# A change to a kernel

A Trainium2 kernel in raw Bass for eight cores. Each change is traced through the code before it is run; then its result is given, and at the end why.

## The inputs

The reference program's inputs, by name, type and shape, before any split over the cores:

~~~text
x: float32 [64, 64, 112, 112]
L0_conv_weight: float32 [64, 64]
L0_conv_bias: float32 [64]
L0_conv_offsets: int32 [64, 2]
L1_conv_weights: float32 [64, 8]
~~~

## The kernel

This version passes the check below.

~~~python
from contextlib import ExitStack
import concourse.bass as bass
from concourse import mybir
import numpy as np
CORES = 8
P = 128
C = 64
BATCH, H, W = 64, 112, 112
IMAGES = BATCH // CORES
HALVES = P // C
IMAGE = C * H * W
SHARE = IMAGES * IMAGE
NORM_GROUPS = 32
MEMBERS = P // NORM_GROUPS
PAD = 3
HALO = -(-(PAD * W + PAD) // 64) * 64
BANK = 512
PAIRS = IMAGES // 2
PLANE = H * W
PIECE = 4 * W
PIECES = PLANE // PIECE
GROUP_PIECES = 2
GROUP = GROUP_PIECES * PIECE
GROUPS = PLANE // GROUP
CHUNK_GROUPS = 2
CHUNK = CHUNK_GROUPS * GROUP
CHUNK_PIECES = CHUNK // PIECE
CHUNK_ROWS = CHUNK // W
CHUNKS = PLANE // CHUNK
SQUARES = CHUNKS + 1
PAIR_BUFS = 3
L0_SLOTS, L1_SLOTS = 2, 2
FIRST_SLOTS = L0_SLOTS + L1_SLOTS
LOW, HIGH = slice(0, C), slice(C, P)
DUOS_AFTER = [(0,) * 7, (0, 0, 1, 1, 1, 1, 1), (1,) * 7, (1,) * 7]
STATS_AFTER = [(0, 0, 0, 4, 0, 0, 4, 0, 4, 0, 4, 0, 4, 0), (1, 2, 2, 3, 2, 3, 3, 3, 3, 3, 3, 0, 0, 0),
               (0, 0, 1, 2, 2, 2, 3, 3, 3, 4, 4, 4, 0, 0), (0,) * 14]
STATS_END = [None] + [max(g for g in range(GROUPS) if pieces[g]) for pieces in STATS_AFTER[1:-1]] + [None]
GROUPS_BY_SCALAR = [(1, 3, 5, 7, 9, 11, 13), (1, 3, 7, 11), (3, 7, 11), ()]
GATHER_AFTER = [4, 5, 4, 4]
STORES_AHEAD = 2
EPS = 1e-5
SKIPPED = float(1 << 25)
assert PLANE % CHUNK == 0 and PIECE <= BANK and IMAGES * IMAGE + 2 * HALO < 1 << 24
assert all(sum(pieces) == PIECES for pieces in STATS_AFTER[1:-1])
assert CHUNK_GROUPS == 2 and sum(sum(duos) for duos in DUOS_AFTER) == (PAIRS - 1) * CHUNKS - 2
TAPS = 8
TAP_STRIDE = TAPS // 2
TAP_COLUMNS = P + (TAPS - 1) * HALVES
IDENTITY, SAME_GROUP, FIRST_TAP = 0, P, 2 * P
PARITY = FIRST_TAP + TAP_COLUMNS
ROW_LIMIT = PARITY + HALVES
SIGNS = ROW_LIMIT + HALVES
W0_ROW = SIGNS + MEMBERS - 1
W1_ROW = W0_ROW + C
BIAS = W1_ROW + TAPS
PARAMETERS = BIAS + 1
PLAIN_STATS, SWAPPED_STATS, PLAIN_MEAN, SWAPPED_MEAN, GROUP_BIAS = 0, 4, 8, 9, 10
def build(nc, x, offsets, parameters, out):
    f32, i32 = mybir.dt.float32, mybir.dt.int32
    ALU, ACT, AX = mybir.AluOpType, mybir.ActivationFunctionType, mybir.AxisListType.X
    x_pairs = x[HALO:HALO + SHARE].rearrange("(n p f) -> n p f", n=PAIRS, p=P)
    x_elements = x.rearrange("(n o) -> n o", o=1)
    out_pairs = out.rearrange("b c h w -> (b c h w)").rearrange("(n p f) -> n p f", n=PAIRS, p=P)
    channel_offsets = offsets.rearrange("(c h) d -> c h d", h=HALVES)[:, 0, :]
    channel_parameters = parameters.rearrange("(c h) d -> c h d", h=HALVES)[:, 0, :]
    with ExitStack() as ctx:
        def sb(name, shape, dt=f32):
            return ctx.enter_context(nc.sbuf_tensor(name, shape, dt))
        def sem(name):
            return ctx.enter_context(nc.semaphore(name))
        pairs = [sb(f"pairs{b}", [P, PLANE]) for b in range(PAIR_BUFS)]
        shifted = [sb(f"shifted{j}", [P, CHUNK]) for j in range(CHUNKS)]
        square_out = sb("square_out", [P, CHUNK], mybir.dt.bfloat16)
        params = sb("params", [P, PARAMETERS])
        identity = sb("identity", [P, C])
        group_mean = sb("group_mean", [P, C])
        group_share = sb("group_share", [P, C])
        w0_unmoved = sb("w0_unmoved", [P, C])
        w0_moved = sb("w0_moved", [P, C])
        w1_blocks = sb("w1_blocks", [P, C])
        w0_plain = sb("w0_plain", [P, 2, C])
        w0_swapped = sb("w0_swapped", [P, 2, C])
        w1_scaled = sb("w1_scaled", [P, 2, C])
        bias0 = sb("bias0", [P, 2, 1])
        bias_and_mean = sb("bias_and_mean", [P, 1])
        bias1 = sb("bias1", [P, 2, 2])
        shift_guess = sb("shift_guess", [P, 2, 1])
        group_bias = sb("group_bias", [P, 1])
        bn = sb("bn", [P, PIECES, 6])
        moments = sb("moments", [P, 3])
        x1_sums = sb("x1_sums", [P, 2, 2, GROUPS])
        x1_totals = sb("x1_totals", [P, 2])
        x_stats = sb("x_stats", [P, 2, 2, 3])
        x1_stats = sb("x1_stats", [P, 3])
        x_small = sb("x_small", [P, 6, 2])
        x1_small = sb("x1_small", [P, 6])
        offs = sb("offs", [P, 2], i32)
        offs_f = sb("offs_f", [P, 2])
        flat_shift = sb("flat_shift", [P, 1])
        unmoved = sb("unmoved", [P, 1])
        to_other = sb("to_other", [P, 1])
        gather_shift = sb("gather_shift", [P, 1])
        start = sb("start", [P, CHUNKS], i32)
        index = sb("index", [P, PAIRS, CHUNKS], i32)
        col_mask = sb("col_mask", [P, 2, PAD], i32)
        row_mask = sb("row_mask", [P, 2, PAD], i32)
        w1_diagonals = pairs[PAIR_BUFS - 1][:, 0:TAPS * C].rearrange("p (j c) -> p j c", j=TAPS)
        slots = [ctx.enter_context(nc.psum_tensor(f"slot{s}", [P, GROUP_PIECES, BANK], f32)) for s in range(L0_SLOTS)]
        l1_slots = [ctx.enter_context(nc.psum_tensor(f"l1_slot{s}", [P, GROUP_PIECES, BANK], f32))
                    for s in range(L1_SLOTS)]
        params_loaded, offsets_loaded = sem("params_loaded"), sem("offsets_loaded")
        matrices_ready, w1_spread, w1_placed = sem("matrices_ready"), sem("w1_spread"), sem("w1_placed")
        w1_taken = sem("w1_taken")
        starts_ready, index_ready, shifted_cleared = sem("starts_ready"), sem("index_ready"), sem("shifted_cleared")
        x_loaded = [[sem(f"x_loaded{b}_{j}") for j in range(CHUNKS)] for b in range(PAIR_BUFS)]
        stored = [[sem(f"stored{b}_{j}") for j in range(CHUNKS)] for b in range(PAIR_BUFS)]
        gathered = [sem(f"gathered{j}") for j in range(CHUNKS)]
        edges_fixed = sem("edges_fixed")
        x_summed, l0_filled, l1_filled = sem("x_summed"), sem("l0_filled"), sem("l1_filled")
        l0_added, l1_evacuated, l1_added = sem("l0_added"), sem("l1_evacuated"), sem("l1_added")
        l0_evacuated = sem("l0_evacuated")
        squares_summed = sem("squares_summed")
        moments_ready, plain_stats, stats_ready = sem("moments_ready"), sem("plain_stats"), sem("stats_ready")
        plain_mean = sem("plain_mean")
        variance_ready, root_ready = sem("variance_ready"), sem("root_ready")
        weights_ready, mean_ready, bias_ready = sem("weights_ready"), sem("mean_ready"), sem("bias_ready")
        dve_step = sem("dve_step")
        def column(at):
            return params[:, at:at + 1]
        bias_in = column(BIAS)
        def swapped(g):
            return g // CHUNK_GROUPS % 2 == 1 or g == GROUPS - 1
        def stores_of(j):
            return sum(1 + swapped(g) for g in {2 * j + (j == CHUNKS - 1), 2 * j})
        def pair(n):
            return pairs[n % PAIR_BUFS]
        def pair_uses(n):
            return n // PAIR_BUFS + 1
        def chunk_span(j):
            return slice(j * CHUNK, (j + 1) * CHUNK)
        def pieces_of(t, g):
            return t[:, g * GROUP:(g + 1) * GROUP].rearrange("p (b c) -> p b c", b=GROUP_PIECES)
        def shifted_pieces(g):
            return pieces_of(shifted[g // CHUNK_GROUPS], g % CHUNK_GROUPS)
        def slot_number(t):
            return t % FIRST_SLOTS if t < GROUPS else t % L0_SLOTS
        def slot_of(t):
            return (slots + l1_slots)[slot_number(t)][:, :, 0:PIECE]
        def by_scalar(t):
            return t % GROUPS in GROUPS_BY_SCALAR[t // GROUPS]
        def wait_l0_out(engine, t):
            scalars = sum(by_scalar(u) for u in range(t + 1))
            engine.wait_ge(l0_added, t + 1 - scalars)
            if scalars:
                engine.wait_ge(l0_evacuated, scalars)
        chains = [("x", 0)]
        for n in range(1, PAIRS):
            chains += [("x", n), ("x1", n - 1)]
        chains.append(("x1", PAIRS - 1))
        def x_chain(n):
            return chains.index(("x", n))
        def x1_chain(n):
            return chains.index(("x1", n))
        TOTAL = PAIRS * GROUPS
        duo_after, first = {}, 0
        for n in range(1, PAIRS):
            for i in range(CHUNKS):
                if DUOS_AFTER[n][i]:
                    duo_after[n, 2 * i] = first
                    first += 1
        leftover, last = range(first, TOTAL // 2 - CHUNKS), range(TOTAL // 2 - CHUNKS, TOTAL // 2)
        def duo_groups(d):
            n, i = divmod(d, CHUNKS)
            first_group = n * GROUPS + (4 * (i // 2) + i % 2 if i < CHUNKS - 1 else GROUPS - 2)
            return first_group, first_group + (2 if i < CHUNKS - 1 else 1)
        def x_turns(n):
            return [("stats", x_chain(n)), ("mean", x_chain(n))]
        turns = x_turns(0) + x_turns(1)
        for n in range(1, PAIRS):
            for g in range(GROUPS):
                if g == 2:
                    turns.append(("stats", x1_chain(n - 1)))
                if g == 4:
                    turns.append(("mean", x1_chain(n - 1)))
                if STATS_END[n] and g == STATS_END[n] + 2:
                    turns.append(("stats", x_chain(n + 1)))
                if (n, g) in duo_after:
                    turns += [("group", t) for t in duo_groups(duo_after[n, g])]
            if STATS_END[n]:
                turns.append(("mean", x_chain(n + 1)))
        for d in leftover:
            turns += [("group", t) for t in duo_groups(d)]
            if d == leftover[0]:
                turns.append(("stats", x1_chain(PAIRS - 1)))
        turns.append(("mean", x1_chain(PAIRS - 1)))
        in_l0_slots = {t: i % L0_SLOTS for i, t in enumerate(t for d in last[1::2] for t in duo_groups(d))}
        turns += [("group", t) for d in last[::2] for t in duo_groups(d)]
        l1_order = [t for kind, t in turns if kind == "group" and t // GROUPS < PAIRS - 1]
        l1_order += [t for d in last for t in duo_groups(d)]
        place = {t: q for q, t in enumerate(l1_order)}
        def taken_by_vector(t):
            at = [n for (n, g), d in duo_after.items() if t in duo_groups(d)]
            return swapped(t % GROUPS) and (t >= TOTAL - GROUPS or at == [PAIRS - 1])
        def wait_l1_out(engine, t):
            by_vector = taken_by_vector(t)
            count = sum(taken_by_vector(u) == by_vector for u in l1_order[:place[t] + 1])
            engine.wait_ge(l1_added if by_vector else l1_evacuated, count)
        def wait_turn(engine, turn):
            at = turns.index(turn)
            if at < L1_SLOTS:
                return
            if at < 2 * L1_SLOTS:
                wait_l0_out(engine, GROUPS - 1)
                return
            kind, number = turns[at - L1_SLOTS]
            if kind == "group":
                wait_l1_out(engine, number)
            else:
                engine.wait_ge(variance_ready if kind == "stats" else bias_ready, number + 1)
        def turn_slot(turn):
            return l1_slots[turns.index(turn) % L1_SLOTS]
        def l1_slot_of(t):
            return (slots[in_l0_slots[t]] if t in in_l0_slots else turn_slot(("group", t)))[:, :, 0:PIECE]
        def stats_bank(kind, number):
            return turn_slot((kind, number))[:, 0, :]
        def piece_of(n, g, k):
            return pieces_of(pair(n), g)[:, k, :]
        block = ctx.enter_context(nc.Block())
        @block.sync
        def _(sp):
            def load(n, j):
                if n >= PAIR_BUFS:
                    sp.wait_ge(stored[n % PAIR_BUFS][j], 16 * stores_of(j) * pair_uses(n - PAIR_BUFS))
                elif n == PAIR_BUFS - 1 and j == 0:
                    sp.wait_ge(w1_placed, 1)
                sp.dma_start(pair(n)[:, chunk_span(j)], x_pairs[n, :, chunk_span(j)]) \
                    .then_inc(x_loaded[n % PAIR_BUFS][j], 16)
            def store_groups(n, first, end, done):
                span = slice(first * GROUP, end * GROUP)
                if not swapped(first):
                    sp.dma_start(out_pairs[n, :, span], pair(n)[:, span]).then_inc(done, 16)
                else:
                    sp.dma_start(out_pairs[n, LOW, span], pair(n)[HIGH, span]).then_inc(done, 16)
                    sp.dma_start(out_pairs[n, HIGH, span], pair(n)[LOW, span]).then_inc(done, 16)
            def store(n, j):
                for t in (n * GROUPS + 2 * j, n * GROUPS + 2 * j + 1):
                    wait_l1_out(sp, t)
                done = stored[n % PAIR_BUFS][j]
                if swapped(2 * j) == swapped(2 * j + 1):
                    store_groups(n, 2 * j, 2 * j + 2, done)
                else:
                    for g in (2 * j, 2 * j + 1):
                        store_groups(n, g, g + 1, done)
            for rows in (LOW, HIGH):
                sp.dma_start(params[rows, :], channel_parameters).then_inc(params_loaded, 16)
            for n in range(PAIR_BUFS):
                if n > 0:
                    sp.wait_ge(gathered[0 if n == 1 else CHUNKS - 1], 16)
                for j in range(CHUNKS):
                    load(n, j)
            for n in range(PAIR_BUFS, PAIRS):
                for j in range(CHUNKS + STORES_AHEAD):
                    if j < CHUNKS:
                        store(n - PAIR_BUFS, j)
                    if j >= STORES_AHEAD:
                        load(n, j - STORES_AHEAD)
            for n in range(PAIRS - PAIR_BUFS, PAIRS):
                for j in range(CHUNKS):
                    store(n, j)
            for b in range(PAIR_BUFS):
                for j in range(CHUNKS):
                    sp.wait_ge(stored[b][j], 16 * stores_of(j) * len(range(b, PAIRS, PAIR_BUFS)))
        @block.gpsimd
        def _(pool):
            nc.gpsimd.iota(start[:], [[CHUNK, CHUNKS]], base=HALO, channel_multiplier=PLANE).then_inc(starts_ready, 1)
            for j in range(CHUNKS):
                nc.gpsimd.memset(shifted[j][:], 0.0).then_inc(shifted_cleared, 1)
            pool.wait_ge(matrices_ready, 1)
            for j in range(TAPS):
                nc.gpsimd.tensor_scalar(w1_diagonals[:, j, :], identity[:], column(W1_ROW + j), 1.0,
                                        ALU.mult, ALU.mult).then_inc(w1_spread, 1)
            pool.wait_ge(shifted_cleared, CHUNKS)
            for n in range(PAIRS):
                pool.wait_ge(index_ready, n + 1)
                pool.wait_ge(x_loaded[n % PAIR_BUFS][GATHER_AFTER[n]], 16 * pair_uses(n))
                for j in range(CHUNKS):
                    if n > 0:
                        pool.wait_ge(l0_filled, (n - 1) * GROUPS + (j + 1) * CHUNK_GROUPS)
                    nc.gpsimd.indirect_dma_start(
                        shifted[j][:], None, x_elements,
                        bass.IndirectOffsetOnAxis(ap=index[:, n, j:j + 1], axis=0),
                        bounds_check=SHARE + 2 * HALO - 1, oob_is_err=False).then_inc(gathered[j], 16)
        @block.scalar
        def _(act):
            squares = 0
            def square(n, first, end):
                nonlocal squares
                wait_l0_out(act, n * GROUPS + end - 1)
                if squares > 0:
                    act.wait_ge(squares_summed, squares)
                at = squares % SQUARES
                nc.scalar.activation(square_out[:, 0:(end - first) * GROUP], pair(n)[:, first * GROUP:end * GROUP],
                                     ACT.Square, bias=shift_guess[:, n % 2, :],
                                     accum_out=x1_sums[:, n % 2, 1, at:at + 1]).then_inc(squares_summed, 1)
                squares += 1
            def layer1(t):
                n, g = divmod(t, GROUPS)
                if g == 0:
                    act.wait_ge(bias_ready, x1_chain(n) + 1)
                act.wait_ge(l1_filled, place[t] + 1)
                side = int(swapped(g))
                nc.scalar.activation(pieces_of(pair(n), g), l1_slot_of(t), ACT.Identity,
                                     bias=bias1[:, n % 2, side:side + 1]).then_inc(l1_evacuated, 1)
            def layer0(t):
                n, g = divmod(t, GROUPS)
                act.wait_ge(bias_ready, x_chain(n) + 1)
                act.wait_ge(l0_filled, t + 1)
                nc.scalar.activation(pieces_of(pair(n), g), slot_of(t), ACT.Identity, bias=bias0[:, n % 2, :],
                                     accum_out=x1_sums[:, n % 2, 0, g:g + 1]).then_inc(l0_evacuated, 1)
            def duo(d):
                for t in duo_groups(d):
                    if not taken_by_vector(t):
                        layer1(t)
            def x_root(n):
                act.wait_ge(variance_ready, x_chain(n) + 1)
                nc.scalar.activation(x_small[:, 2, :], x_small[:, 1, :], ACT.Sqrt).then_inc(root_ready, 1)
            def x1_root(n):
                act.wait_ge(variance_ready, x1_chain(n) + 1)
                nc.scalar.activation(x1_small[:, 2:3], x1_small[:, 1:2], ACT.Sqrt).then_inc(root_ready, 1)
            for rows in (LOW, HIGH):
                act.dma_start(offs[rows, :], channel_offsets).then_inc(offsets_loaded, 16)
            act.wait_ge(w1_placed, 1)
            nc.scalar.activation(w1_blocks[:], slots[0][:, 0, 0:C], ACT.Identity).then_inc(w1_taken, 1)
            x_root(0)
            for n in range(PAIRS):
                for g in range(GROUPS):
                    if n == 0 and by_scalar(g):
                        layer0(g)
                    if g == 2 and n > 0:
                        x1_root(n - 1)
                    if STATS_END[n] and g == STATS_END[n] + 2:
                        x_root(n + 1)
                    if g == 0 and n > 1:
                        square(n - 1, GROUPS - 1, GROUPS)
                    elif g == GROUPS - 1:
                        square(n, g - 1, g)
                    elif g > 0 and g % CHUNK_GROUPS == 0:
                        square(n, g - CHUNK_GROUPS, g)
                    at, side = g - g % 2, g % 2
                    if (n, at) in duo_after:
                        t = duo_groups(duo_after[n, at])[side]
                        if not taken_by_vector(t):
                            layer1(t)
                    if n > 0 and by_scalar(n * GROUPS + g):
                        layer0(n * GROUPS + g)
                if n == 0:
                    square(0, GROUPS - 1, GROUPS)
                    x_root(1)
            square(PAIRS - 1, GROUPS - 1, GROUPS)
            for d in leftover:
                if d == leftover[-1]:
                    x1_root(PAIRS - 1)
                duo(d)
            for d in last:
                duo(d)
        @block.vector
        def _(dve):
            steps = 0
            def then(ins):
                nonlocal steps
                steps += 1
                ins.then_inc(dve_step, 1)
                dve.wait_ge(dve_step, steps)
            V = nc.vector
            V.memset(to_other[LOW, :], float(C * PLANE))
            V.memset(to_other[HIGH, :], -float(C * PLANE))
            V.memset(x1_sums[:, :, 1, SQUARES:], 0.0)
            dve.wait_ge(offsets_loaded, 32)
            then(V.tensor_copy(offs_f[:], offs[:]))
            then(V.scalar_tensor_tensor(flat_shift[:], offs_f[:, 0:1], float(W), offs_f[:, 1:2], ALU.mult, ALU.add))
            then(V.tensor_scalar(unmoved[:], flat_shift[:], 0.0, None, ALU.is_equal))
            then(V.scalar_tensor_tensor(gather_shift[:], unmoved[:], SKIPPED, flat_shift[:], ALU.mult, ALU.add))
            then(V.tensor_tensor(gather_shift[:], gather_shift[:], to_other[:], ALU.add))
            dve.wait_ge(starts_ready, 1)
            for n in range(PAIRS):
                V.tensor_scalar(index[:, n, :], start[:], gather_shift[:], float(n * HALVES * IMAGE),
                                ALU.add, ALU.add).then_inc(index_ready, 1)
            dve.wait_ge(params_loaded, 32)
            V.tensor_scalar(identity[:], params[:, IDENTITY:IDENTITY + P:HALVES], 1.0, None, ALU.mult)
            V.tensor_scalar(group_mean[:], params[:, SAME_GROUP:SAME_GROUP + P:HALVES], 1 / HALVES, None, ALU.mult)
            V.tensor_scalar(group_share[:], params[:, SAME_GROUP:SAME_GROUP + P:HALVES], 1 / (HALVES * PLANE), None,
                            ALU.mult).then_inc(matrices_ready, 1)
            for side in range(2):
                for k in range(PAD):
                    past, op = ((0.0, ALU.is_lt), (float(PAD - 1), ALU.is_gt))[side]
                    V.tensor_scalar(row_mask[:, side, k:k + 1], offs_f[:, 0:1], float(k), past, ALU.add, op)
                    V.tensor_scalar(col_mask[:, side, k:k + 1], offs_f[:, 1:2], float(k), past, ALU.add, op)
            w0_rows = params[:, W0_ROW:W0_ROW + C]
            then(V.tensor_scalar(w0_unmoved[:], w0_rows, unmoved[:], None, ALU.mult))
            then(V.tensor_tensor(w0_moved[:], w0_rows, w0_unmoved[:], ALU.subtract))
            def piece_stats(n, k):
                if k % CHUNK_PIECES == 0:
                    dve.wait_ge(x_loaded[n % PAIR_BUFS][k // CHUNK_PIECES], 16 * pair_uses(n))
                return V.bn_stats(bn[:, k, :], pair(n)[:, k * PIECE:(k + 1) * PIECE])
            def x_moments():
                then(V.bn_aggr(moments[:, 0:2], bn[:].rearrange("p k s -> p (k s)")))
                V.tensor_scalar(moments[:, 2:3], column(SIGNS), moments[:, 0:1], None, ALU.mult) \
                    .then_inc(moments_ready, 1)
            def next_pieces(n, first, end):
                for k in range(first, end):
                    ins = piece_stats(n, k)
                    if k == PIECES - 1:
                        then(ins)
                        x_moments()
            def x_variance(n):
                stats = x_stats[:, n % 2, :, :]
                dve.wait_ge(stats_ready, x_chain(n) + 1)
                bank = stats_bank("stats", x_chain(n))
                V.tensor_copy(stats[:, 0, :], bank[:, PLAIN_STATS:PLAIN_STATS + 3])
                then(V.tensor_copy(stats[:, 1, :], bank[:, SWAPPED_STATS:SWAPPED_STATS + 3]))
                V.scalar_tensor_tensor(shift_guess[:, n % 2, :], stats[:, 0, 0:1], -1.0, group_bias[:],
                                       ALU.mult, ALU.subtract)
                V.tensor_tensor(bias_and_mean[:], bias_in, stats[:, 0, 0:1], ALU.add)
                then(V.tensor_tensor(x_small[:, 0, :], stats[:, :, 2], stats[:, :, 2], ALU.mult))
                V.scalar_tensor_tensor(x_small[:, 1, :], x_small[:, 0, :], EPS, stats[:, :, 1], ALU.add, ALU.add) \
                    .then_inc(variance_ready, 1)
            def x_weights(n):
                s = x_small
                dve.wait_ge(root_ready, x_chain(n) + 1)
                then(V.reciprocal(s[:, 0, :], s[:, 2, :]))
                then(V.tensor_tensor(s[:, 3, :], s[:, 0, :], s[:, 1, :], ALU.mult))
                then(V.scalar_tensor_tensor(s[:, 4, :], s[:, 3, :], -0.5, s[:, 0, :], ALU.mult, ALU.mult))
                then(V.scalar_tensor_tensor(s[:, 5, :], s[:, 4, :], 1.5, s[:, 0, :], ALU.add, ALU.mult))
                V.scalar_tensor_tensor(w0_plain[:, n % 2, :], w0_unmoved[:], s[:, 5, 0:1], identity[:],
                                       ALU.mult, ALU.add)
                V.tensor_scalar(w0_swapped[:, n % 2, :], w0_moved[:], s[:, 5, 1:2], None, ALU.mult) \
                    .then_inc(weights_ready, 1)
            def x_bias(n):
                dve.wait_ge(mean_ready, x_chain(n) + 1)
                bank = stats_bank("mean", x_chain(n))
                V.tensor_tensor(bias0[:, n % 2, :], bias_and_mean[:], bank[:, PLAIN_MEAN:PLAIN_MEAN + 1],
                                ALU.subtract).then_inc(bias_ready, 1)
                dve.wait_ge(bias_ready, x_chain(n) + 1)
            def x1_moments(n):
                dve.wait_ge(squares_summed, (n + 1) * SQUARES)
                V.reduce_sum(x1_totals[:], x1_sums[:, n % 2, :, :], AX).then_inc(moments_ready, 1)
            def x1_variance(n):
                s = x1_small
                dve.wait_ge(stats_ready, x1_chain(n) + 1)
                bank = stats_bank("stats", x1_chain(n))
                V.tensor_copy(x1_stats[:, 2:3], bank[:, SWAPPED_STATS:SWAPPED_STATS + 1])
                then(V.tensor_copy(x1_stats[:, 0:2], bank[:, PLAIN_STATS:PLAIN_STATS + 2]))
                then(V.tensor_tensor(s[:, 0:1], x1_stats[:, 0:1], shift_guess[:, n % 2, :], ALU.add))
                then(V.scalar_tensor_tensor(s[:, 4:5], s[:, 0:1], s[:, 0:1], x1_stats[:, 1:2],
                                            ALU.mult, ALU.subtract))
                V.tensor_scalar(s[:, 1:2], s[:, 4:5], -1.0, EPS, ALU.mult, ALU.add).then_inc(variance_ready, 1)
            def x1_weights(n):
                s = x1_small
                dve.wait_ge(root_ready, x1_chain(n) + 1)
                then(V.reciprocal(s[:, 0:1], s[:, 2:3]))
                then(V.scalar_tensor_tensor(s[:, 3:4], s[:, 0:1], s[:, 1:2], s[:, 0:1], ALU.mult, ALU.mult))
                then(V.tensor_scalar(s[:, 4:5], s[:, 3:4], -0.5, 1.5, ALU.mult, ALU.add))
                then(V.tensor_tensor(s[:, 5:6], s[:, 0:1], s[:, 4:5], ALU.mult))
                V.scalar_tensor_tensor(w1_scaled[:, n % 2, :], w1_blocks[:], s[:, 5:6], identity[:],
                                       ALU.mult, ALU.add).then_inc(weights_ready, 1)
            def x1_bias(n):
                dve.wait_ge(mean_ready, x1_chain(n) + 1)
                bank = stats_bank("mean", x1_chain(n))
                V.tensor_tensor(bias1[:, n % 2, 0:1], x1_stats[:, 0:1], bank[:, PLAIN_MEAN:PLAIN_MEAN + 1],
                                ALU.subtract)
                V.tensor_tensor(bias1[:, n % 2, 1:2], x1_stats[:, 2:3], bank[:, SWAPPED_MEAN:SWAPPED_MEAN + 1],
                                ALU.subtract).then_inc(bias_ready, 1)
            def edge(n, j):
                dve.wait_ge(gathered[j], 16 * (n + 1))
                mean = x_stats[:, n % 2, 1, 0:1].unsqueeze(2)
                for side, at in ((0, 0), (1, CHUNKS - 1)):
                    if j == at:
                        first = side * (CHUNK - PAD * W)
                        outer = shifted[j][:, first:first + PAD * W].rearrange("p (h w) -> p h w", w=W)
                        then(V.copy_predicated(outer, row_mask[:, side, :].unsqueeze(2).to_broadcast([P, PAD, W]),
                                               mean.to_broadcast([P, PAD, W])))
                columns = bass.AP(tensor=shifted[j], offset=0,
                                  ap=[[CHUNK, P], [W, CHUNK_ROWS], [W - PAD, 2], [1, PAD]])
                V.copy_predicated(
                    columns, col_mask[:].unsqueeze(1).to_broadcast([P, CHUNK_ROWS, 2, PAD]),
                    mean.unsqueeze(3).to_broadcast([P, CHUNK_ROWS, 2, PAD])).then_inc(edges_fixed, 1)
            def layer0(n, g):
                t = n * GROUPS + g
                dve.wait_ge(l0_filled, t + 1)
                V.tensor_scalar(pieces_of(pair(n), g), slot_of(t), bias0[:, n % 2, :], None,
                                ALU.add, ALU.add, accum_out=x1_sums[:, n % 2, 0, g:g + 1]).then_inc(l0_added, 1)
            def swapped_group(t):
                n, g = divmod(t, GROUPS)
                dve.wait_ge(l1_filled, place[t] + 1)
                V.tensor_scalar(pieces_of(pair(n), g), l1_slot_of(t), bias1[:, n % 2, 1:2], None,
                                ALU.add).then_inc(l1_added, 1)
            for k in range(PIECES):
                ins = piece_stats(0, k)
            then(ins)
            x_moments()
            dve.wait_ge(stats_ready, 1)
            then(V.tensor_copy(group_bias[:], stats_bank("stats", 0)[:, GROUP_BIAS:GROUP_BIAS + 1]))
            x_variance(0)
            x_weights(0)
            edge(0, 0)
            x_bias(0)
            edge(0, 1)
            for n in range(PAIRS):
                has_next = n + 1 < PAIRS
                taken = 0
                for g in range(GROUPS):
                    if g % 2 == 1 and (n, g - 1) in duo_after:
                        t = duo_groups(duo_after[n, g - 1])[1]
                        if taken_by_vector(t):
                            dve.wait_ge(bias_ready, x1_chain(t // GROUPS) + 1)
                            swapped_group(t)
                    if not by_scalar(n * GROUPS + g):
                        layer0(n, g)
                    if g % CHUNK_GROUPS == 0 and 2 <= g // CHUNK_GROUPS + 2 < CHUNKS:
                        edge(n, g // CHUNK_GROUPS + 2)
                    if n > 0:
                        if g == 0:
                            x1_moments(n - 1)
                        if g == 1:
                            x1_variance(n - 1)
                        if g == 2:
                            x1_weights(n - 1)
                        if g == 3:
                            x1_bias(n - 1)
                    if has_next:
                        next_pieces(n + 1, taken, taken + STATS_AFTER[n][g])
                        taken += STATS_AFTER[n][g]
                        if STATS_END[n]:
                            if g == STATS_END[n] + 1:
                                x_variance(n + 1)
                            if g == STATS_END[n] + 2:
                                x_weights(n + 1)
                                edge(n + 1, 0)
                if n == 0:
                    next_pieces(1, taken, PIECES)
                    x_variance(1)
                    dve.wait_ge(w1_taken, 1)
                    x_weights(1)
                    edge(1, 0)
                if has_next:
                    x_bias(n + 1)
                    edge(n + 1, 1)
            x1_moments(PAIRS - 1)
            x1_variance(PAIRS - 1)
            x1_weights(PAIRS - 1)
            x1_bias(PAIRS - 1)
            dve.wait_ge(bias_ready, x1_chain(PAIRS - 1) + 1)
            for d in last:
                swapped_group(duo_groups(d)[1])
        @block.tensor
        def _(pe):
            beside = None
            def from_shifted(t, k):
                n, g = divmod(t, GROUPS)
                if k == 0:
                    if g % CHUNK_GROUPS == 0:
                        pe.wait_ge(edges_fixed, n * CHUNKS + g // CHUNK_GROUPS + 1)
                    pe.wait_ge(x_summed, t + 1)
                into, weight = slot_of(t)[:, k, :], w0_swapped[:, n % 2, :]
                piece = shifted_pieces(g)[:, k, :]
                nc.tensor.matmul(into[HIGH, :], weight[LOW, :], piece[LOW, :], start=False, stop=True)
                ins = nc.tensor.matmul(into[LOW, :], weight[HIGH, :], piece[HIGH, :], start=False, stop=True)
                if k == GROUP_PIECES - 1:
                    ins.then_inc(l0_filled, 1)
            def layer1(t, k):
                n, g = divmod(t, GROUPS)
                if g == 0 and k == 0:
                    pe.wait_ge(weights_ready, x1_chain(n) + 1)
                if k == 0:
                    if t not in in_l0_slots:
                        wait_turn(pe, ("group", t))
                    elif place[t] - 2 * L1_SLOTS in [place[u] for u in in_l0_slots]:
                        wait_l1_out(pe, l1_order[place[t] - 2 * L1_SLOTS])
                    else:
                        wait_l0_out(pe, TOTAL - 1)
                into, weight, piece = l1_slot_of(t)[:, k, :], w1_scaled[:, n % 2, :], piece_of(n, g, k)
                to_low, to_high = (HIGH, LOW) if swapped(g) else (LOW, HIGH)
                nc.tensor.matmul(into[to_low, :], weight[LOW, :], piece[LOW, :], start=True, stop=True)
                ins = nc.tensor.matmul(into[to_high, :], weight[HIGH, :], piece[HIGH, :], start=True, stop=True)
                if k == GROUP_PIECES - 1:
                    ins.then_inc(l1_filled, 1)
            def in_swapped_tiles(k):
                if beside is not None:
                    work, t = beside
                    work(t, k)
            def layer0(n, g):
                nonlocal beside
                t = n * GROUPS + g
                if g == 0:
                    pe.wait_ge(weights_ready, x_chain(n) + 1)
                if t == FIRST_SLOTS - 1:
                    pe.wait_ge(bias_ready, 1)
                used_by = [u for u in range(t) if slot_number(u) == slot_number(t)]
                if used_by:
                    wait_l0_out(pe, used_by[-1])
                weight = w0_plain[:, n % 2, :]
                for k in range(GROUP_PIECES):
                    into, piece = slot_of(t)[:, k, :], piece_of(n, g, k)
                    nc.tensor.matmul(into[LOW, :], weight[LOW, :], piece[LOW, :], start=True, stop=False)
                    ins = nc.tensor.matmul(into[HIGH, :], weight[HIGH, :], piece[HIGH, :], start=True, stop=False)
                    if k == GROUP_PIECES - 1:
                        ins.then_inc(x_summed, 1)
                    in_swapped_tiles(k)
                beside = from_shifted, t
            def duo_behind(d):
                nonlocal beside
                for k in range(GROUP_PIECES):
                    layer1(duo_groups(d)[0], k)
                    in_swapped_tiles(k)
                beside = layer1, duo_groups(d)[1]
            def duo(d):
                for k in range(GROUP_PIECES):
                    for t in duo_groups(d):
                        layer1(t, k)
            def finish_group():
                nonlocal beside
                for k in range(GROUP_PIECES):
                    in_swapped_tiles(k)
                beside = None
            def x_group_stats(n):
                number = x_chain(n)
                pe.wait_ge(moments_ready, number + 1)
                wait_turn(pe, ("stats", number))
                bank = stats_bank("stats", number)
                for rows in (LOW, HIGH):
                    ins = nc.tensor.matmul(bank[rows, PLAIN_STATS:PLAIN_STATS + 3], group_mean[rows, :],
                                           moments[rows, :], start=True, stop=True)
                ins.then_inc(plain_stats, 1)
                pe.wait_ge(plain_stats, number + 1)
                for rows, others in ((LOW, HIGH), (HIGH, LOW)):
                    ins = nc.tensor.matmul(bank[others, SWAPPED_STATS:SWAPPED_STATS + 3], group_mean[rows, :],
                                           moments[rows, :], start=True, stop=True)
                ins.then_inc(stats_ready, 1)
            def x1_group_stats(n):
                number = x1_chain(n)
                pe.wait_ge(moments_ready, number + 1)
                wait_turn(pe, ("stats", number))
                bank = stats_bank("stats", number)
                for rows in (LOW, HIGH):
                    ins = nc.tensor.matmul(bank[rows, PLAIN_STATS:PLAIN_STATS + 2], group_share[rows, :],
                                           x1_totals[rows, :], start=True, stop=True)
                ins.then_inc(plain_stats, 1)
                pe.wait_ge(plain_stats, number + 1)
                for rows, others in ((LOW, HIGH), (HIGH, LOW)):
                    ins = nc.tensor.matmul(bank[others, SWAPPED_STATS:SWAPPED_STATS + 1], group_share[rows, :],
                                           x1_totals[rows, 0:1], start=True, stop=True)
                ins.then_inc(stats_ready, 1)
            def x_mean_product(n):
                number = x_chain(n)
                pe.wait_ge(weights_ready, number + 1)
                wait_turn(pe, ("mean", number))
                bank = stats_bank("mean", number)
                mean = x_stats[:, n % 2, :, 0]
                at = slice(PLAIN_MEAN, PLAIN_MEAN + 1)
                for rows in (LOW, HIGH):
                    ins = nc.tensor.matmul(bank[rows, at], w0_plain[rows, n % 2, :], mean[rows, 0:1],
                                           start=True, stop=False)
                ins.then_inc(plain_mean, 1)
                pe.wait_ge(plain_mean, number + 1)
                for rows, others in ((LOW, HIGH), (HIGH, LOW)):
                    ins = nc.tensor.matmul(bank[others, at], w0_swapped[rows, n % 2, :], mean[rows, 1:2],
                                           start=False, stop=True)
                ins.then_inc(mean_ready, 1)
            def x1_mean_product(n):
                number = x1_chain(n)
                pe.wait_ge(weights_ready, number + 1)
                wait_turn(pe, ("mean", number))
                bank = stats_bank("mean", number)
                for rows in (LOW, HIGH):
                    ins = nc.tensor.matmul(bank[rows, PLAIN_MEAN:PLAIN_MEAN + 1], w1_scaled[rows, n % 2, :],
                                           x1_stats[rows, 0:1], start=True, stop=True)
                ins.then_inc(plain_mean, 1)
                pe.wait_ge(plain_mean, number + 1)
                for rows, others in ((LOW, HIGH), (HIGH, LOW)):
                    ins = nc.tensor.matmul(bank[others, SWAPPED_MEAN:SWAPPED_MEAN + 1], w1_scaled[rows, n % 2, :],
                                           x1_stats[rows, 0:1], start=True, stop=True)
                ins.then_inc(mean_ready, 1)
            pe.wait_ge(matrices_ready, 1)
            pe.wait_ge(params_loaded, 32)
            for rows in (LOW, HIGH):
                nc.tensor.matmul(stats_bank("stats", 0)[rows, GROUP_BIAS:GROUP_BIAS + 1], group_mean[rows, :], bias_in[rows, :],
                                 start=True, stop=True)
            pe.wait_ge(w1_spread, TAPS)
            for j in range(TAPS):
                at = FIRST_TAP + (TAPS - 1 - j) * HALVES
                for rows in (LOW, HIGH):
                    ins = nc.tensor.matmul(slots[0][rows, 0, 0:C], params[rows, at:at + P:HALVES], w1_diagonals[rows, j, :],
                                           start=j == 0, stop=j == TAPS - 1)
            ins.then_inc(w1_placed, 1)
            x_group_stats(0)
            x_mean_product(0)
            pe.wait_ge(w1_taken, 1)
            for n in range(PAIRS):
                for g in range(GROUPS):
                    layer0(n, g)
                    if n > 0:
                        if g == 2:
                            x1_group_stats(n - 1)
                        if g == 4:
                            x1_mean_product(n - 1)
                    if STATS_END[n] and g == STATS_END[n] + 2:
                        x_group_stats(n + 1)
                    if (n, g) in duo_after:
                        duo_behind(duo_after[n, g])
                    elif n > 0 and g % 2 == 0:
                        finish_group()
                finish_group()
                if n == 0:
                    x_group_stats(1)
                if n + 1 < PAIRS:
                    x_mean_product(n + 1)
            for d in leftover:
                duo(d)
                if d == leftover[0]:
                    x1_group_stats(PAIRS - 1)
            x1_mean_product(PAIRS - 1)
            for d in last:
                duo(d)
def _constants():
    partition = np.arange(P)
    half, member = partition % HALVES, partition % MEMBERS
    same_group = np.kron(np.eye(NORM_GROUPS), np.ones((MEMBERS, MEMBERS)))
    first_tap = (partition // HALVES * TAP_STRIDE * HALVES + half)[:, None]
    taps = (np.arange(TAP_COLUMNS)[None, :] - (TAPS - 1) * HALVES - first_tap) % P == 0
    parity = np.stack([half == 0, half == 1], axis=1)
    far = 4 * H
    limits = np.stack([np.where(half == 0, 0, -far), np.where(half == 1, PAD - 1, far)], axis=1)
    signs = np.array([[1, 1, -1, -1], [1, -1, 1, -1], [1, -1, -1, 1]])[:, member].T
    return np.concatenate([np.eye(P), same_group, taps, parity, limits, signs], axis=1).astype(np.float32)
def kernel(**inputs):
    import concourse.bacc as bacc
    from concourse.bass_utils import run_bass_kernel_spmd
    nc = bacc.Bacc("TRN2", target_bir_lowering=False, num_devices=CORES)
    w0, w1, b0, offsets = (np.repeat(np.asarray(inputs[name]), HALVES, axis=0) for name in
                           ("L0_conv_weight", "L1_conv_weights", "L0_conv_bias", "L0_conv_offsets"))
    shared = {"in_offsets": offsets,
              "in_parameters": np.concatenate([_constants(), w0, w1, b0[:, None]], axis=1)}
    x = np.ascontiguousarray(inputs["x"]).reshape(-1)
    around = np.zeros(HALO, x.dtype)
    x = np.concatenate([around, x, around])
    per_core = [{"in_x": x[c * SHARE:(c + 1) * SHARE + 2 * HALO], **shared}
                for c in range(CORES)]
    args = [nc.dram_tensor(name, a.shape, mybir.dt.from_np(a.dtype), kind="ExternalInput").ap()
            for name, a in per_core[0].items()]
    out = nc.dram_tensor("out", (IMAGES, C, H, W), mybir.dt.float32, kind="ExternalOutput").ap()
    build(nc, *args, out)
    results = run_bass_kernel_spmd(nc, per_core, core_ids=list(range(CORES))).results
    return np.concatenate([r["out"] for r in results])
~~~

## The check

Each version is built for the chip and then run in the instruction-level simulator with its race detector on. The run must end, and the outputs must be finite and agree with the reference within bounds. A version can fail by a data race, a semaphore race, a deadlock, NaN or inf, wrong values, a read of memory that it has not written, or a refusal by the build. The simulator fills memory that was never written with NaN and refuses most reads of bytes that still belong to an earlier tile.

## Change 1, to the kernel above

~~~diff
--- before.py
+++ after.py
@@ -103,8 +103,12 @@
         gather_shift = sb("gather_shift", [P, 1])
         start = sb("start", [P, CHUNKS], i32)
         index = sb("index", [P, PAIRS, CHUNKS], i32)
-        col_mask = sb("col_mask", [P, 2, PAD], i32)
-        row_mask = sb("row_mask", [P, 2, PAD], i32)
+        col_mask = sb("col_mask", [P, 2, PAD])
+        row_mask = sb("row_mask", [P, 2, PAD])
+        col_kept = sb("col_kept", [P, 2, PAD])
+        row_kept = sb("row_kept", [P, 2, PAD])
+        col_mean = sb("col_mean", [P, 2, PAD])
+        row_mean = sb("row_mean", [P, 2, PAD])
         w1_diagonals = pairs[PAIR_BUFS - 1][:, 0:TAPS * C].rearrange("p (j c) -> p j c", j=TAPS)
         slots = [ctx.enter_context(nc.psum_tensor(f"slot{s}", [P, GROUP_PIECES, BANK], f32)) for s in range(L0_SLOTS)]
         l1_slots = [ctx.enter_context(nc.psum_tensor(f"l1_slot{s}", [P, GROUP_PIECES, BANK], f32))
@@ -116,7 +120,7 @@
         x_loaded = [[sem(f"x_loaded{b}_{j}") for j in range(CHUNKS)] for b in range(PAIR_BUFS)]
         stored = [[sem(f"stored{b}_{j}") for j in range(CHUNKS)] for b in range(PAIR_BUFS)]
         gathered = [sem(f"gathered{j}") for j in range(CHUNKS)]
-        edges_fixed = sem("edges_fixed")
+        masks_ready, pool_step, edges_fixed = sem("masks_ready"), sem("pool_step"), sem("edges_fixed")
         x_summed, l0_filled, l1_filled = sem("x_summed"), sem("l0_filled"), sem("l1_filled")
         l0_added, l1_evacuated, l1_added = sem("l0_added"), sem("l1_evacuated"), sem("l1_added")
         l0_evacuated = sem("l0_evacuated")
@@ -281,16 +285,57 @@
                 nc.gpsimd.tensor_scalar(w1_diagonals[:, j, :], identity[:], column(W1_ROW + j), 1.0,
                                         ALU.mult, ALU.mult).then_inc(w1_spread, 1)
             pool.wait_ge(shifted_cleared, CHUNKS)
+            pool.wait_ge(masks_ready, 1)
+            steps = 0
+            def then(ins):
+                nonlocal steps
+                steps += 1
+                ins.then_inc(pool_step, 1)
+                pool.wait_ge(pool_step, steps)
+            def gather(n, j):
+                nc.gpsimd.indirect_dma_start(
+                    shifted[j][:], None, x_elements, bass.IndirectOffsetOnAxis(ap=index[:, n, j:j + 1], axis=0),
+                    bounds_check=SHARE + 2 * HALO - 1, oob_is_err=False).then_inc(gathered[j], 16)
+            def edge_means(n):
+                pool.wait_ge(weights_ready, x_chain(n) + 1)
+                mean = x_stats[:, n % 2, 1, 0:1]
+                nc.gpsimd.tensor_scalar(row_mean[:], row_mask[:], mean, 1.0, ALU.mult, ALU.mult)
+                then(nc.gpsimd.tensor_scalar(col_mean[:], col_mask[:], mean, 1.0, ALU.mult, ALU.mult))
+            def edge(n, j):
+                pool.wait_ge(gathered[j], 16 * (n + 1))
+                for side, at in ((0, 0), (1, CHUNKS - 1)):
+                    if j == at:
+                        first = side * (CHUNK - PAD * W)
+                        outer = shifted[j][:, first:first + PAD * W].rearrange("p (h w) -> p h w", w=W)
+                        kept, mean = (t[:, side, :].unsqueeze(2).to_broadcast([P, PAD, W]) for t in (row_kept, row_mean))
+                        then(nc.gpsimd.tensor_tensor(outer, outer, kept, ALU.mult))
+                        then(nc.gpsimd.tensor_tensor(outer, outer, mean, ALU.add))
+                columns = bass.AP(tensor=shifted[j], offset=0,
+                                  ap=[[CHUNK, P], [W, CHUNK_ROWS], [W - PAD, 2], [1, PAD]])
+                kept, mean = (t[:].unsqueeze(1).to_broadcast([P, CHUNK_ROWS, 2, PAD]) for t in (col_kept, col_mean))
+                then(nc.gpsimd.tensor_tensor(columns, columns, kept, ALU.mult))
+                nc.gpsimd.tensor_tensor(columns, columns, mean, ALU.add).then_inc(edges_fixed, 1)
+            pool.wait_ge(index_ready, 1)
+            pool.wait_ge(x_loaded[0][GATHER_AFTER[0]], 16)
+            for j in range(CHUNKS):
+                gather(0, j)
+            edge_means(0)
+            for j in range(2):
+                edge(0, j)
             for n in range(PAIRS):
-                pool.wait_ge(index_ready, n + 1)
-                pool.wait_ge(x_loaded[n % PAIR_BUFS][GATHER_AFTER[n]], 16 * pair_uses(n))
                 for j in range(CHUNKS):
-                    if n > 0:
-                        pool.wait_ge(l0_filled, (n - 1) * GROUPS + (j + 1) * CHUNK_GROUPS)
-                    nc.gpsimd.indirect_dma_start(
-                        shifted[j][:], None, x_elements,
-                        bass.IndirectOffsetOnAxis(ap=index[:, n, j:j + 1], axis=0),
-                        bounds_check=SHARE + 2 * HALO - 1, oob_is_err=False).then_inc(gathered[j], 16)
+                    if j + 2 < CHUNKS:
+                        edge(n, j + 2)
+                    if n + 1 < PAIRS:
+                        if j == 0:
+                            pool.wait_ge(index_ready, n + 2)
+                            pool.wait_ge(x_loaded[(n + 1) % PAIR_BUFS][GATHER_AFTER[n + 1]], 16 * pair_uses(n + 1))
+                        pool.wait_ge(l0_filled, n * GROUPS + (j + 1) * CHUNK_GROUPS)
+                        gather(n + 1, j)
+                if n + 1 < PAIRS:
+                    edge_means(n + 1)
+                    for j in range(2):
+                        edge(n + 1, j)
         @block.scalar
         def _(act):
             squares = 0
@@ -396,6 +441,10 @@
                     past, op = ((0.0, ALU.is_lt), (float(PAD - 1), ALU.is_gt))[side]
                     V.tensor_scalar(row_mask[:, side, k:k + 1], offs_f[:, 0:1], float(k), past, ALU.add, op)
                     V.tensor_scalar(col_mask[:, side, k:k + 1], offs_f[:, 1:2], float(k), past, ALU.add, op)
+            then(V.tensor_scalar(row_mask[:, 1, PAD - 1:PAD], offs_f[:, 0:1], float(PAD - 1), float(PAD - 1),
+                                 ALU.add, ALU.is_gt))
+            V.tensor_scalar(row_kept[:], row_mask[:], -1.0, 1.0, ALU.mult, ALU.add)
+            V.tensor_scalar(col_kept[:], col_mask[:], -1.0, 1.0, ALU.mult, ALU.add).then_inc(masks_ready, 1)
             w0_rows = params[:, W0_ROW:W0_ROW + C]
             then(V.tensor_scalar(w0_unmoved[:], w0_rows, unmoved[:], None, ALU.mult))
             then(V.tensor_tensor(w0_moved[:], w0_rows, w0_unmoved[:], ALU.subtract))
@@ -471,20 +520,6 @@
                                 ALU.subtract)
                 V.tensor_tensor(bias1[:, n % 2, 1:2], x1_stats[:, 2:3], bank[:, SWAPPED_MEAN:SWAPPED_MEAN + 1],
                                 ALU.subtract).then_inc(bias_ready, 1)
-            def edge(n, j):
-                dve.wait_ge(gathered[j], 16 * (n + 1))
-                mean = x_stats[:, n % 2, 1, 0:1].unsqueeze(2)
-                for side, at in ((0, 0), (1, CHUNKS - 1)):
-                    if j == at:
-                        first = side * (CHUNK - PAD * W)
-                        outer = shifted[j][:, first:first + PAD * W].rearrange("p (h w) -> p h w", w=W)
-                        then(V.copy_predicated(outer, row_mask[:, side, :].unsqueeze(2).to_broadcast([P, PAD, W]),
-                                               mean.to_broadcast([P, PAD, W])))
-                columns = bass.AP(tensor=shifted[j], offset=0,
-                                  ap=[[CHUNK, P], [W, CHUNK_ROWS], [W - PAD, 2], [1, PAD]])
-                V.copy_predicated(
-                    columns, col_mask[:].unsqueeze(1).to_broadcast([P, CHUNK_ROWS, 2, PAD]),
-                    mean.unsqueeze(3).to_broadcast([P, CHUNK_ROWS, 2, PAD])).then_inc(edges_fixed, 1)
             def layer0(n, g):
                 t = n * GROUPS + g
                 dve.wait_ge(l0_filled, t + 1)
@@ -503,9 +538,7 @@
             then(V.tensor_copy(group_bias[:], stats_bank("stats", 0)[:, GROUP_BIAS:GROUP_BIAS + 1]))
             x_variance(0)
             x_weights(0)
-            edge(0, 0)
             x_bias(0)
-            edge(0, 1)
             for n in range(PAIRS):
                 has_next = n + 1 < PAIRS
                 taken = 0
@@ -517,8 +550,6 @@
                             swapped_group(t)
                     if not by_scalar(n * GROUPS + g):
                         layer0(n, g)
-                    if g % CHUNK_GROUPS == 0 and 2 <= g // CHUNK_GROUPS + 2 < CHUNKS:
-                        edge(n, g // CHUNK_GROUPS + 2)
                     if n > 0:
                         if g == 0:
                             x1_moments(n - 1)
@@ -536,16 +567,13 @@
                                 x_variance(n + 1)
                             if g == STATS_END[n] + 2:
                                 x_weights(n + 1)
-                                edge(n + 1, 0)
                 if n == 0:
                     next_pieces(1, taken, PIECES)
                     x_variance(1)
                     dve.wait_ge(w1_taken, 1)
                     x_weights(1)
-                    edge(1, 0)
                 if has_next:
                     x_bias(n + 1)
-                    edge(n + 1, 1)
             x1_moments(PAIRS - 1)
             x1_variance(PAIRS - 1)
             x1_weights(PAIRS - 1)
~~~

### Trace

1. The hunks, in order.
- `col_mask`/`row_mask` become f32; `col_kept`, `row_kept`, `col_mean`, `row_mean` are new, 24 bytes a partition each.
- Semaphores `masks_ready` and `pool_step` are added.
- The Pool block gains `then`, `gather`, `edge_means` and `edge`, with a new loop that interleaves `edge(n, j + 2)` and `gather(n + 1, j)`.
- The Vector block gains a second write of `row_mask[:, 1, PAD - 1:PAD]` and the two `kept` writes.
- Vector's `edge` and all its calls go, with their `gathered` waits.

2. Space. CHUNK is 1792 and CHUNKS 7. `pairs` take 150528 bytes, `shifted` 50176, `square_out` 3584, `params` 478*4 = 1912. The six 64-column matrices take 1536 and the three double ones 1536. That is 209272; biases 40, `bn` 672, statistics 376, offsets and indices 172, masks 48 and the new tensors 96 give 210676. About 208 KiB, some 212,800 bytes, is usable. Rounding each small tensor to 32 bytes adds some hundreds of bytes, so it fits.

3. Legality on Pool. All edge operands are SBUF f32. `columns` has free dims 16, 2, 3, and the broadcast operands have the same shape. `edge_means` uses a pointer scalar and 1.0 with two mults, the form `w1_diagonals` uses. No PSUM is touched.

4. Arithmetic. With a mask of 1, x*0 + mean gives the mean; with 0, x*1 + 0 gives x. `shifted` is memset on all partitions before a gather, so skipped channels hold finite bytes. A cell under both masks gets the mean twice. The values agree with the predicated copy.

5. Does Pool read `x_stats` after it is written? `pool.wait_ge(weights_ready, x_chain(n) + 1)`: the thresholds are 1, 2, 4, 6 for n = 0..3, and Vector runs `x_variance(n)` before that increment. The next write of the same half is `x_variance(n + 2)`. Vector reaches it after `l0_filled` counts of pair n, which need `edges_fixed`, which follows `edge_means(n)` on Pool. Ordered.

6. Are `row_mean` and `col_mean` overwritten too early? The last reader in pair n is `edge(n, 6)`, at j = 4, whose final add only increments `edges_fixed`. Before `edge_means(n + 1)`, Pool waits at j = 6 for `l0_filled` at n*14 + 14, which PE reaches only past `edges_fixed` 7n + 7. In the other direction, `then` sits on the second instruction only; each Q7 core is a strict FIFO by the Trainium skill's TensorE page, so the `row_mean` share is done first. Closed.

7. Within `edge`, the row multiply, row add and column multiply each end in a wait on `pool_step`, and the last add feeds `edges_fixed`. `gather(n + 1, j)` waits `l0_filled` n*14 + 2(j+1), so PE has read chunk j. For j = 0, n = 0 that is 2. `edge(n + 1, 0)` waits `gathered[0]` at 16(n+2). Ordered.

8. Can Pool's single order deadlock? At start, `edge_means(0)` needs `x_weights(0)`, hence the root on Scalar, hence `w1_placed`, hence `w1_spread`, issued earlier by Pool. In the loop at n = 2, j = 0, Pool waits `x_loaded[0][4]` >= 32 before `edge(2, 3)`. SP issues `load(3, 4)` after `store(0, 6)`, which needs groups 12 and 13. Those are duo 6, placed at (2, 2): group 12 runs beside `from_shifted` of (2, 2), group 13 in `layer0(2, 3)`. These need only `edge(2, 0)` and `edge(2, 1)`. The slot wait for 13 is `variance_ready` of `x1_variance(1)`, at g = 1 on Vector, with no later edge. No cycle. Elsewhere within a pair the edges stay two chunks ahead, up to its last chunk.

9. Removed waits on Vector. `x_bias` keeps its own `bias_ready` wait before `layer0`; `x_variance` and `x_weights` hold their own `then` calls. Nothing read by Vector depended on the waits of `edge`.

10. The mask writes. In the loop the last trip, side = 1 and k = 2, writes `row_mask[:, 1, 2:3]`, then `col_mask[:, 1, 2:3]`. None of these carries an increment. The new line is `then(V.tensor_scalar(row_mask[:, 1, PAD - 1:PAD], ...))`, with the same operator and constants, so the same bytes are written a second time, two instructions later on Vector. Does anything order the two writes? No wait lies between; the `then` waits after the second write. The value is identical, so the result cannot change. After it, `row_kept` and `col_kept` read masks that are complete, because the wait covers the last of a FIFO queue.

11. Does a same-engine write over a write count as unordered? The Trainium skill's VectorE page warns that its pipeline flush is not a data-visibility fence, with measured stale reads; for two writes it does not say. The kernel gives a hint: Scalar's `square` waits on `squares_summed` before each reuse of `square_out`, a scratch that nobody reads, whose accumulator columns differ. That wait serves only a write over a write on one engine. Vector's old `edge` also waited between its overlapping writes, although a predicated copy may read its destination. The duplicate mask write has no such wait, so it is the one overlapping pair on Vector that nothing but queue order separates.

12. Weighing. The Pool move itself holds: `weights_ready`, `pool_step`, `edges_fixed` and `l0_filled` close its accesses, and the schedule has no cycle. The doubtful place is the second write of `row_mask[:, 1, 2:3]`, which is met at the start on every schedule if the detector counts same-engine writes, and is harmless if it credits queue order. The forecast leans narrowly to a data race there.

Verdict before the run: it fails with a data race (chance of passing: 47 in 100).

### Result

The version failed with a data race.

~~~text
RaceCondition: Single-core race (core 0)
WRITE(row_mask) without proper synchronization with prior op WRITE(row_mask) which is DVE instruction #26, but this WRITE is only synchronized with DVE instructions through #8.
Prior Instruction I-825 : DVE TensorScalarPtr out=[dt.float32@row_mask_set+5:[[6, 128], [1, 1]]] in=[dt.float32@offs_f_set:[[2, 128], [1, 1]], 2, 2] op0=AluOpType.add reverse0=False op1=AluOpType.is_gt reverse1=False apply_transpose=False is_tensor_scalar_addr=False is_scalar_tensor_tensor=False is_tensor_tensor_scan=False negate_second_output=False 
Current Instruction I-827 : DVE TensorScalarPtr out=[dt.float32@row_mask_set+5:[[6, 128], [1, 1]]] in=[dt.float32@offs_f_set:[[2, 128], [1, 1]], 2, 2] op0=AluOpType.add reverse0=False op1=AluOpType.is_gt reverse1=False apply_transpose=False is_tensor_scalar_addr=False is_scalar_tensor_tensor=False is_tensor_tensor_scan=False negate_second_output=False  update:S[dve_step]++1
~~~

## Trying a fix

Steps 10 and 11 found it: I-825, DVE instruction #26, is the loop's last `row_mask` write, and I-827, synchronized only through #8, is the added duplicate. The repair needs one write per byte, with a `dve_step` wait on the mask writes before `row_kept` reads.

~~~diff
--- before.py
+++ after.py
@@ -441,7 +441,5 @@
                     past, op = ((0.0, ALU.is_lt), (float(PAD - 1), ALU.is_gt))[side]
                     V.tensor_scalar(row_mask[:, side, k:k + 1], offs_f[:, 0:1], float(k), past, ALU.add, op)
-                    V.tensor_scalar(col_mask[:, side, k:k + 1], offs_f[:, 1:2], float(k), past, ALU.add, op)
-            then(V.tensor_scalar(row_mask[:, 1, PAD - 1:PAD], offs_f[:, 0:1], float(PAD - 1), float(PAD - 1),
-                                 ALU.add, ALU.is_gt))
+                    then(V.tensor_scalar(col_mask[:, side, k:k + 1], offs_f[:, 1:2], float(k), past, ALU.add, op))
             V.tensor_scalar(row_kept[:], row_mask[:], -1.0, 1.0, ALU.mult, ALU.add)
             V.tensor_scalar(col_kept[:], col_mask[:], -1.0, 1.0, ALU.mult, ALU.add).then_inc(masks_ready, 1)
~~~

Each mask byte is now written once. The wait after the last `col_mask` write also covers the `row_mask` write queued before it, so both `kept` writes read finished masks. `then` counts its own six extra increments, and no other engine waits on `dve_step`. No tensor is added. The remaining risk is a fault in the moved edges that the early stop hid; their waits recount as closed, so a pass is likely. Chance of passing: 87 in 100.

The patched version passed the check.

The run confirms the patched version under the check; it was not run on a chip. The patch cures the fault, since the second `row_mask` write is gone and the edges stay on Pool. It orders more than needed: one wait after the last trip would do. The forecast's "six extra increments" should be five: six calls of `then` replace one. The cause's "needs one write per byte" is too strong, because a wait between the two writes would also order them.

## Why change 1 failed

The rule behind the message is that two overlapping Vector writes need a wait that covers the first, or an explicit drain, between them; queue order does not count, even for equal bytes. In the kernel before the change, each mask element had one writer, so no such pair existed.

On a chip, both instructions compute the same value from `offs_f`, with the same constants and operators. Whichever lands last leaves the same bytes, so only the checker objects, by the code; this was not run on a chip.

The trace in hindsight. The forecast of the trace was right, and steps 10 and 11 decided it. Step 11 inferred the rule from the wait on `square_out`, with Vector's old `edge` as a weaker hint; the result settles that doubt.

Step 6 holds where it says "each Q7 core is a strict FIFO by the Trainium skill's TensorE page, so the `row_mean` share is done first". Queue order alone is not enough for the checker, as the result shows on Vector, but here a wait follows: the `col_mean` increment comes after the `row_mean` write on the same queue, and the wait on it precedes every `edge` of that pair. The patched version keeps these lines.

Step 10's closing words, that the wait covers the last of a FIFO queue, fit the patched version: each `row_mask` write has no increment of its own and is covered by the wait on the `col_mask` write behind it.

To carry over. When a change adds a write to bytes that an earlier instruction on the same Vector queue already writes, look for a semaphore wait or an explicit drain between the two, even if the values are identical.
